# Reordering the Vector engine's tail of the inter-image phase: layer-1 value copies interleaved with score centring, the last high-band norm and the layer-1 query/key split

A Trainium2 kernel in raw Bass, reviewed for correctness before it was run.

## The reference

~~~python
import numpy as np
import jax
import jax.numpy as jnp
def _softmax(x, axis=-1):
    return jax.nn.softmax(x, axis=axis)
def _gelu(x):
    return jax.nn.gelu(x, approximate=True)
def _silu(x):
    return jax.nn.silu(x)
def _sigmoid(x):
    return jax.nn.sigmoid(x)
def _layernorm(x, axis=-1, eps=1e-5):
    m = jnp.mean(x, axis=axis, keepdims=True)
    v = jnp.var(x, axis=axis, keepdims=True)
    return (x - m) / jnp.sqrt(v + eps)
def _scatter_add(tgt, idx, src, axis=0):
    return tgt.at[idx].add(src)
def _segment_sum(src, seg, n):
    return jax.ops.segment_sum(src, seg, n)
kernel_name = 'mk_conv_seq_d2_conv_nchw128_54ff0b'
def setup_inputs(seed: int = 0):
    np.random.seed(seed)
    _w = jnp.asarray
    def _rec_inputs():
        import jax
        import jax.numpy as jnp
        _gk = jax.random.key(seed)
        x = -0.0002928 + 1 * jax.random.normal(jax.random.fold_in(_gk, 1), (8, 128, 64, 64), jnp.float32)
        return x
    x = _rec_inputs()
    def _L0_conv_setup():
        import jax, jax.numpy as jnp
        import numpy as np
        DIM = 128
        HEADS = 8
        K_RATIO = 0.5
        LAYER_SCALE = 0.1
        EPS = 1e-06
        def _group_norm(x, g, b, groups):
            B, C, H, W = x.shape
            xg = x.reshape(B, groups, -1)
            mu = xg.mean(-1, keepdims=True)
            var = xg.var(-1, keepdims=True)
            xn = ((xg - mu) * jax.lax.rsqrt(var + EPS)).reshape(B, C, H, W)
            return xn * g[:, None, None] + b[:, None, None]
        def _conv1x1(x, w):
            return jnp.einsum('oc,bchw->bohw', w, x)
        def _l2norm(t):
            return t / jnp.maximum(jnp.linalg.norm(t, axis=-1, keepdims=True), 1e-12)
        def _sparse_attn(ll, qkv_w, proj_w, g, b):
            B, C, H, W = ll.shape
            N = H * W
            nh = HEADS
            hd = C // nh
            scale = hd ** (-0.5)
            qkv = _conv1x1(ll, qkv_w).reshape(B, 3, nh, hd, N)
            q = jnp.swapaxes(qkv[:, 0], -1, -2)
            k = jnp.swapaxes(qkv[:, 1], -1, -2)
            v = jnp.swapaxes(qkv[:, 2], -1, -2)
            q = _l2norm(q)
            k = _l2norm(k)
            attn = jnp.einsum('bhnd,bhmd->bhnm', q, k) * scale
            attn = jnp.clip(attn, -32.0, 32.0)
            k_num = max(int(N * K_RATIO), 1)
            if k_num < N:
                _, idx = jax.lax.top_k(attn, k_num)
                flat_attn = attn.reshape(-1, N)
                rows = jnp.arange(flat_attn.shape[0])[:, None]
                mask = jnp.zeros(flat_attn.shape, dtype=bool).at[rows, idx.reshape(-1, k_num)].set(True)
                attn = jnp.where(mask.reshape(attn.shape), attn, jnp.float32(-1000000000.0))
            attn = jax.nn.softmax(attn, axis=-1)
            out = jnp.einsum('bhnm,bhmd->bhnd', attn, v)
            out = jnp.swapaxes(out, 2, 3).reshape(B, C, H, W)
            out = _conv1x1(out, proj_w)
            return _group_norm(out, g, b, min(32, C // 4))
        def _high_enhance(h, dw_w, g1, b1, pw_w, g2, b2, alpha):
            C = h.shape[1]
            groups = min(32, C // 8)
            y = jax.lax.conv_general_dilated(h, dw_w, window_strides=(1, 1), padding='SAME', feature_group_count=C, dimension_numbers=('NCHW', 'OIHW', 'NCHW'))
            y = jax.nn.silu(_group_norm(y, g1, b1, groups))
            y = _group_norm(_conv1x1(y, pw_w), g2, b2, groups)
            return h + alpha[0] * y
        def _iwt(ll, lh, hl, hh):
            a = ll - lh - hl + hh
            bq = ll - lh + hl - hh
            c = ll + lh - hl - hh
            d = ll + lh + hl + hh
            B, C, H, W = ll.shape
            row_even = jnp.stack([a, c], axis=-1)
            row_odd = jnp.stack([bq, d], axis=-1)
            h = jnp.stack([row_even, row_odd], axis=3)
            return h.reshape(B, C, 2 * H, 2 * W)
        def _ffn(x, w1, g1, b1, w2, g2, b2):
            d = x.shape[1]
            groups = min(32, d // 4)
            y = _group_norm(_conv1x1(x, w1), g1, b1, groups)
            y = jax.nn.gelu(y, approximate=False)
            return _group_norm(_conv1x1(y, w2), g2, b2, groups)
        key = jax.random.key(seed)
        ks = jax.random.split(key, 18)
        d = DIM
        hd3 = d * 3
        f = lambda k, shape, s=0.05: jax.random.normal(k, shape, dtype=jnp.float32) * s
        return {'x': jax.random.normal(ks[0], (8, d, 64, 64), dtype=jnp.float32), 'qkv_w': f(ks[1], (3 * d, d)), 'proj_w': f(ks[2], (d, d)), 'attn_gn_g': 1.0 + f(ks[3], (d,)), 'attn_gn_b': f(ks[4], (d,)), 'he_dw_w': f(ks[5], (hd3, 1, 3, 3)), 'he_gn1_g': 1.0 + f(ks[6], (hd3,)), 'he_gn1_b': f(ks[7], (hd3,)), 'he_pw_w': f(ks[8], (hd3, hd3)), 'he_gn2_g': 1.0 + f(ks[9], (hd3,)), 'he_gn2_b': f(ks[10], (hd3,)), 'alpha': jnp.array([0.1], dtype=jnp.float32), 'ffn_w1': f(ks[11], (2 * d, d)), 'ffn_gn1_g': 1.0 + f(ks[12], (2 * d,)), 'ffn_gn1_b': f(ks[13], (2 * d,)), 'ffn_w2': f(ks[14], (d, 2 * d)), 'ffn_gn2_g': 1.0 + f(ks[15], (d,)), 'ffn_gn2_b': f(ks[16], (d,))}
    _L0_conv_all = _L0_conv_setup()
    _L0_conv_in = {k: v for k, v in _L0_conv_all.items() if k in ('qkv_w', 'proj_w', 'attn_gn_g', 'attn_gn_b', 'he_dw_w', 'he_gn1_g', 'he_gn1_b', 'he_pw_w', 'he_gn2_g', 'he_gn2_b', 'alpha', 'ffn_w1', 'ffn_gn1_g', 'ffn_gn1_b', 'ffn_w2', 'ffn_gn2_g', 'ffn_gn2_b', )}
    del _L0_conv_all
    def _L1_conv_setup():
        import jax, jax.numpy as jnp
        import numpy as np
        import math
        B, C, H, W = (8, 128, 64, 64)
        R = 16
        key = jax.random.key(seed)
        ks = jax.random.split(key, 10)
        s = 0.05
        return {'x': jax.random.normal(ks[0], (B, C, H, W), dtype=jnp.float32), 'Wq': jax.random.normal(ks[1], (R, C), dtype=jnp.float32) * s, 'bq': jax.random.normal(ks[2], (R,), dtype=jnp.float32) * s, 'Wk': jax.random.normal(ks[3], (R, C), dtype=jnp.float32) * s, 'bk': jax.random.normal(ks[4], (R,), dtype=jnp.float32) * s, 'Wv': jax.random.normal(ks[5], (C, C), dtype=jnp.float32) * s, 'bv': jax.random.normal(ks[6], (C,), dtype=jnp.float32) * s, 'Wo': jax.random.normal(ks[7], (C, C), dtype=jnp.float32) * s, 'bo': jax.random.normal(ks[8], (C,), dtype=jnp.float32) * s, 'gamma': jax.random.normal(ks[9], (1,), dtype=jnp.float32)}
    _L1_conv_all = _L1_conv_setup()
    _L1_conv_in = {k: v for k, v in _L1_conv_all.items() if k in ('Wq', 'bq', 'Wk', 'bk', 'Wv', 'bv', 'Wo', 'bo', 'gamma', )}
    del _L1_conv_all
    return {
        "x": x,
        "L0_conv_qkv_w": _L0_conv_in["qkv_w"],
        "L0_conv_proj_w": _L0_conv_in["proj_w"],
        "L0_conv_attn_gn_g": _L0_conv_in["attn_gn_g"],
        "L0_conv_attn_gn_b": _L0_conv_in["attn_gn_b"],
        "L0_conv_he_dw_w": _L0_conv_in["he_dw_w"],
        "L0_conv_he_gn1_g": _L0_conv_in["he_gn1_g"],
        "L0_conv_he_gn1_b": _L0_conv_in["he_gn1_b"],
        "L0_conv_he_pw_w": _L0_conv_in["he_pw_w"],
        "L0_conv_he_gn2_g": _L0_conv_in["he_gn2_g"],
        "L0_conv_he_gn2_b": _L0_conv_in["he_gn2_b"],
        "L0_conv_alpha": _L0_conv_in["alpha"],
        "L0_conv_ffn_w1": _L0_conv_in["ffn_w1"],
        "L0_conv_ffn_gn1_g": _L0_conv_in["ffn_gn1_g"],
        "L0_conv_ffn_gn1_b": _L0_conv_in["ffn_gn1_b"],
        "L0_conv_ffn_w2": _L0_conv_in["ffn_w2"],
        "L0_conv_ffn_gn2_g": _L0_conv_in["ffn_gn2_g"],
        "L0_conv_ffn_gn2_b": _L0_conv_in["ffn_gn2_b"],
        "L1_conv_Wq": _L1_conv_in["Wq"],
        "L1_conv_bq": _L1_conv_in["bq"],
        "L1_conv_Wk": _L1_conv_in["Wk"],
        "L1_conv_bk": _L1_conv_in["bk"],
        "L1_conv_Wv": _L1_conv_in["Wv"],
        "L1_conv_bv": _L1_conv_in["bv"],
        "L1_conv_Wo": _L1_conv_in["Wo"],
        "L1_conv_bo": _L1_conv_in["bo"],
        "L1_conv_gamma": _L1_conv_in["gamma"],
    }
def reference(x, L0_conv_qkv_w, L0_conv_proj_w, L0_conv_attn_gn_g, L0_conv_attn_gn_b, L0_conv_he_dw_w, L0_conv_he_gn1_g, L0_conv_he_gn1_b, L0_conv_he_pw_w, L0_conv_he_gn2_g, L0_conv_he_gn2_b, L0_conv_alpha, L0_conv_ffn_w1, L0_conv_ffn_gn1_g, L0_conv_ffn_gn1_b, L0_conv_ffn_w2, L0_conv_ffn_gn2_g, L0_conv_ffn_gn2_b, L1_conv_Wq, L1_conv_bq, L1_conv_Wk, L1_conv_bk, L1_conv_Wv, L1_conv_bv, L1_conv_Wo, L1_conv_bo, L1_conv_gamma):
    import jax
    import jax.numpy as jnp
    def _L0_conv_ref(x, qkv_w, proj_w, attn_gn_g, attn_gn_b, he_dw_w, he_gn1_g, he_gn1_b, he_pw_w, he_gn2_g, he_gn2_b, alpha, ffn_w1, ffn_gn1_g, ffn_gn1_b, ffn_w2, ffn_gn2_g, ffn_gn2_b):
        import jax, jax.numpy as jnp
        import numpy as np
        DIM = 128
        HEADS = 8
        K_RATIO = 0.5
        LAYER_SCALE = 0.1
        EPS = 1e-06
        def _group_norm(x, g, b, groups):
            B, C, H, W = x.shape
            xg = x.reshape(B, groups, -1)
            mu = xg.mean(-1, keepdims=True)
            var = xg.var(-1, keepdims=True)
            xn = ((xg - mu) * jax.lax.rsqrt(var + EPS)).reshape(B, C, H, W)
            return xn * g[:, None, None] + b[:, None, None]
        def _conv1x1(x, w):
            return jnp.einsum('oc,bchw->bohw', w, x)
        def _l2norm(t):
            return t / jnp.maximum(jnp.linalg.norm(t, axis=-1, keepdims=True), 1e-12)
        def _sparse_attn(ll, qkv_w, proj_w, g, b):
            B, C, H, W = ll.shape
            N = H * W
            nh = HEADS
            hd = C // nh
            scale = hd ** (-0.5)
            qkv = _conv1x1(ll, qkv_w).reshape(B, 3, nh, hd, N)
            q = jnp.swapaxes(qkv[:, 0], -1, -2)
            k = jnp.swapaxes(qkv[:, 1], -1, -2)
            v = jnp.swapaxes(qkv[:, 2], -1, -2)
            q = _l2norm(q)
            k = _l2norm(k)
            attn = jnp.einsum('bhnd,bhmd->bhnm', q, k) * scale
            attn = jnp.clip(attn, -32.0, 32.0)
            k_num = max(int(N * K_RATIO), 1)
            if k_num < N:
                _, idx = jax.lax.top_k(attn, k_num)
                flat_attn = attn.reshape(-1, N)
                rows = jnp.arange(flat_attn.shape[0])[:, None]
                mask = jnp.zeros(flat_attn.shape, dtype=bool).at[rows, idx.reshape(-1, k_num)].set(True)
                attn = jnp.where(mask.reshape(attn.shape), attn, jnp.float32(-1000000000.0))
            attn = jax.nn.softmax(attn, axis=-1)
            out = jnp.einsum('bhnm,bhmd->bhnd', attn, v)
            out = jnp.swapaxes(out, 2, 3).reshape(B, C, H, W)
            out = _conv1x1(out, proj_w)
            return _group_norm(out, g, b, min(32, C // 4))
        def _high_enhance(h, dw_w, g1, b1, pw_w, g2, b2, alpha):
            C = h.shape[1]
            groups = min(32, C // 8)
            y = jax.lax.conv_general_dilated(h, dw_w, window_strides=(1, 1), padding='SAME', feature_group_count=C, dimension_numbers=('NCHW', 'OIHW', 'NCHW'))
            y = jax.nn.silu(_group_norm(y, g1, b1, groups))
            y = _group_norm(_conv1x1(y, pw_w), g2, b2, groups)
            return h + alpha[0] * y
        def _iwt(ll, lh, hl, hh):
            a = ll - lh - hl + hh
            bq = ll - lh + hl - hh
            c = ll + lh - hl - hh
            d = ll + lh + hl + hh
            B, C, H, W = ll.shape
            row_even = jnp.stack([a, c], axis=-1)
            row_odd = jnp.stack([bq, d], axis=-1)
            h = jnp.stack([row_even, row_odd], axis=3)
            return h.reshape(B, C, 2 * H, 2 * W)
        def _ffn(x, w1, g1, b1, w2, g2, b2):
            d = x.shape[1]
            groups = min(32, d // 4)
            y = _group_norm(_conv1x1(x, w1), g1, b1, groups)
            y = jax.nn.gelu(y, approximate=False)
            return _group_norm(_conv1x1(y, w2), g2, b2, groups)
        x1 = x[:, :, 0::2, 0::2]
        x2 = x[:, :, 1::2, 0::2]
        x3 = x[:, :, 0::2, 1::2]
        x4 = x[:, :, 1::2, 1::2]
        ll = (x1 + x2 + x3 + x4) * 0.5
        lh = (-x1 - x2 + x3 + x4) * 0.5
        hl = (-x1 + x2 - x3 + x4) * 0.5
        hh = (x1 - x2 - x3 + x4) * 0.5
        high = jnp.concatenate([lh, hl, hh], axis=1)
        ll_out = _sparse_attn(ll, qkv_w, proj_w, attn_gn_g, attn_gn_b)
        high_out = _high_enhance(high, he_dw_w, he_gn1_g, he_gn1_b, he_pw_w, he_gn2_g, he_gn2_b, alpha)
        C = ll.shape[1]
        x_rec = _iwt(ll + ll_out, high_out[:, :C], high_out[:, C:2 * C], high_out[:, 2 * C:])
        out = x + LAYER_SCALE * x_rec
        out = out + LAYER_SCALE * _ffn(out, ffn_w1, ffn_gn1_g, ffn_gn1_b, ffn_w2, ffn_gn2_g, ffn_gn2_b)
        return out
    def _L1_conv_ref(x, Wq, bq, Wk, bk, Wv, bv, Wo, bo, gamma):
        import jax, jax.numpy as jnp
        import numpy as np
        import math
        B, C, H, W = (8, 128, 64, 64)
        R = 16
        b, c, h, w = x.shape
        n = h * w
        xf = x.reshape(b, c, n)
        q = jnp.einsum('rc,bcn->bnr', Wq, xf) + bq
        k = jnp.einsum('rc,bcn->brn', Wk, xf) + bk[:, None]
        v = jnp.einsum('oc,bcn->bon', Wv, xf) + bv[:, None]
        scale = 1.0 / math.sqrt(R)
        attn = jax.nn.softmax(jnp.einsum('bnr,brm->bnm', q, k) * scale, axis=-1)
        out = jnp.einsum('bcm,bnm->bcn', v, attn)
        out = jnp.einsum('oc,bcn->bon', Wo, out) + bo[:, None]
        out = gamma[0] * out + xf
        return out.reshape(b, c, h, w)
    def _gn(v, G=32, eps=1e-5):
        B_, C_, H_, W_ = v.shape
        g = v.reshape(B_, G, C_ // G, H_, W_)
        m = jnp.mean(g, axis=(2, 3, 4), keepdims=True)
        s = jnp.var(g, axis=(2, 3, 4), keepdims=True)
        return ((g - m) / jnp.sqrt(s + eps)).reshape(v.shape)
    def _ln_c(v, eps=1e-6):
        m = jnp.mean(v, axis=1, keepdims=True)
        s = jnp.var(v, axis=1, keepdims=True)
        return (v - m) / jnp.sqrt(s + eps)
    def _ln_t(v, eps=1e-5):
        m = jnp.mean(v, axis=-1, keepdims=True)
        s = jnp.var(v, axis=-1, keepdims=True)
        return (v - m) / jnp.sqrt(s + eps)
    def _to_tokens(v):
        B_, C_, H_, W_ = v.shape
        return v.reshape(B_, C_, H_ * W_).transpose(0, 2, 1)
    def _from_tokens(t, like):
        B_, C_, H_, W_ = like.shape
        return t.transpose(0, 2, 1).reshape(B_, C_, H_, W_)
    x = _L0_conv_ref(x, L0_conv_qkv_w, L0_conv_proj_w, L0_conv_attn_gn_g, L0_conv_attn_gn_b, L0_conv_he_dw_w, L0_conv_he_gn1_g, L0_conv_he_gn1_b, L0_conv_he_pw_w, L0_conv_he_gn2_g, L0_conv_he_gn2_b, L0_conv_alpha, L0_conv_ffn_w1, L0_conv_ffn_gn1_g, L0_conv_ffn_gn1_b, L0_conv_ffn_w2, L0_conv_ffn_gn2_g, L0_conv_ffn_gn2_b)
    x = _L1_conv_ref(x, L1_conv_Wq, L1_conv_bq, L1_conv_Wk, L1_conv_bk, L1_conv_Wv, L1_conv_bv, L1_conv_Wo, L1_conv_bo, L1_conv_gamma)
    return x
_drawn_inputs = setup_inputs
def setup_inputs(seed=0):
    import zlib
    import numpy as np
    out = dict(_drawn_inputs(seed))
    spreads = {}
    factors = {'L0_conv_attn_gn_g': 8.0,
     'L0_conv_attn_gn_b': 8.0,
     'L0_conv_he_dw_w': 4.254,
     'L0_conv_he_gn1_g': 8.0,
     'L0_conv_he_gn1_b': 8.0,
     'L0_conv_he_pw_w': 3.919,
     'L0_conv_he_gn2_g': 8.0,
     'L0_conv_he_gn2_b': 8.0,
     'L0_conv_ffn_gn1_g': 8.0,
     'L0_conv_ffn_gn1_b': 8.0,
     'L0_conv_ffn_gn2_g': 8.0,
     'L0_conv_ffn_gn2_b': 8.0,
     'L1_conv_Wq': 8.0,
     'L1_conv_bq': 8.0,
     'L1_conv_Wk': 8.0,
     'L1_conv_bk': 64.0,
     'L1_conv_Wv': 8.0,
     'L1_conv_bv': 8.0,
     'L1_conv_Wo': 8.0,
     'L1_conv_bo': 45.222}
    for name, (base, spread) in spreads.items():
        noise = np.random.default_rng([zlib.crc32(name.encode()), seed]).standard_normal(out[name].shape)
        drawn = base * np.exp(spread * noise) if base else spread * noise
        out[name] = jnp.asarray(drawn.astype(out[name].dtype))
    for name, factor in factors.items():
        out[name] = (out[name] * factor).astype(out[name].dtype)
    return out
~~~

## The kernel before

This version deadlocked:

~~~text
DeadlockException: Deadlock detected!
simulate(): machine quiescent with 36 timeline(s) still parked — deadlock:
  core 0 I-13708: parked on DeviceAcquire { device: Engine { engine: Activation, component: WAIT_STAGE }, role: OTHER, parts: DeviceParts { mask: 65535, mode: 0 } }
  core 0 I-13708: parked on SemWait { wait: SyncWait { sync_type: semaphore, id: 124, ant_name: Some("s_S"), wait_mode: sem_ge_reg, wait_value: None, wait_reg: Some("Activation_tmp_13705") }, receive_overhead_ns: 8 }
  core 0 I-13710: parked on DeviceAcquire { device: Engine { engine: Activation, component: WAIT_STAGE }, role: OTHER, parts: DeviceParts { mask: 65535, mode: 0 } }
  core 0 I-21112: parked on SemWait { wait: SyncWait { sync_type: semaphore, id: 125, ant_name: Some("s_eva"), wait_mode: sem_ge_reg, wait_value: None, wait_reg: Some("DVE_tmp_21109") }, receive_overhead_ns: 7 }
  core 0 I-21114: parked on DeviceAcquire { device: Engine { engine: DVE, component: WAIT_STAGE }, role: OTHER, parts: DeviceParts { mask: 65535, mode: 0 } }
  core 0 I-21115: parked on DeviceAcquire { device: Engine { engine: DVE, component: WAIT_STAGE }, role: OTHER, parts: DeviceParts { mask: 65535, mode: 0 } }
  core 0 I-21116: parked on DeviceAcquire { device: Engine { engine: DVE, component: WAIT_STAGE }, role: OTHER, parts: DeviceParts { mask: 65535, mode: 0 } }
  core 0 I-21118: parked on DeviceAcquire { device: Engine { engine: DVE, component: WAIT_STAGE }, role: OTHER, parts: DeviceParts { mask: 65535, mode: 0 } }
[cut]
~~~

Parts that the change does not touch are left out, as marked.

~~~python
import concourse.bass as bass
from concourse import mybir
from contextlib import ExitStack
import numpy as np
from collections import namedtuple
B, C, H, W = 8, 128, 64, 64
N1 = H * W
HH = H // 2
N0 = HH * HH
NH, HD = 8, 16
KEEP = N0 // 2
NT = N0 // 128
PAIRS = NH // 2
R = 16
MT1 = N1 // 128
NCH = N1 // 512
TERMS = [(0, 0), (0, 1), (0, 2), (1, 0), (1, 1), (2, 0)]
KS = 16 * len(TERMS)
KA = KS + 3
COUNTS = 3
BISECT = 32
NPE = 1
ROOT = 0.338444 * 2.0 ** -64
GAIN = [6600.0, 10500.0]
def shares(*rest):
    return [[[4 * g + i for i in range(4) if (k, g) not in rest] for g in range(2)] for k in range(COUNTS)]
ON_ACT = [[shares((1, 1)) for h in range(NH)], [shares() for h in range(NH)]]
ON_DVE = [[[[[i for i in range(4 * g, 4 * g + 4) if i not in c[g]] for g in range(2)] for c in t[h]] for h in range(NH)]
# ... lines 29 to 37 left out
ACT_RUN, DVE_RUN = [running(t) for t in ON_ACT], [running(t) for t in ON_DVE]
# ... lines 39 to 41 left out
V_BQK, V_BV, V_BO, V_ALPHA, V_GAMMA, NVEC = 20, 21, 22, 23, 24, 25
GN_CH = [4, 12, 12, 8, 4]
GN_BLK = [1, 3, 3, 2, 1]
GN_G = [V_AG, V_H1G, V_H2G, V_F1G, V_F2G]
GN_B = [V_AB, V_H1B, V_H2B, V_F1B, V_F2B]
GN_IND = [0, 1, 1, 4, 0]
# ... lines 48 to 67 left out
def dwt_attention_kernel(nc, x, qkvT, projT, dw, pwT, w1T, w2T, qk1T, wv, woT, vec, cst, cstT, out,
                         images=B, taps=None):
    fp32, bf16, u32 = mybir.dt.float32, mybir.dt.bfloat16, mybir.dt.uint32
    ALU, ACT, AX = mybir.AluOpType, mybir.ActivationFunctionType, mybir.AxisListType
    ctx = ExitStack()
    with ctx:
        def sb(name, shape, dt=fp32):
            return ctx.enter_context(nc.sbuf_tensor(name, shape, dt))
        def sem(name):
            return ctx.enter_context(nc.semaphore(name))
        scr0 = nc.dram_tensor("scr0", [3, 128, 2, N0], bf16, kind="Internal").ap()
        scr1 = nc.dram_tensor("scr1", [3, 32, N1], bf16, kind="Internal").ap()
        scrL = nc.dram_tensor("scrL", [3, 128, N0], fp32, kind="Internal").ap()
        scrX = nc.dram_tensor("scrX", [B, 128, N1], fp32, kind="Internal").ap()
        scrO = nc.dram_tensor("scrO", [NH, HD, N0], fp32, kind="Internal").ap()
        scrD = nc.dram_tensor("scrD", [NH, N0], fp32, kind="Internal").ap()
# ... lines 84 to 107 left out
        ON = sb("ON", [128, 4, 128])
        XR = sb("XR", [128, 2, 512])
        YO = sb("YO", [128, 2, 512])
        PAD = sb("PAD", [128, 3, HH + 2, HH + 2])
        VT = sb("VT", [128, NT, NH, HD + 1])
        OT = sb("OT", [128, 2, 256])
        OD = sb("OD", [128, 2, 8])
        ODR = sb("ODR", [128, 2, 8])
        OX = sb("OX", [128, 256])
        SUM = sb("SUM", [128, 2, NT])
        CA = sb("CA", [128, 2, NT])
        CD = sb("CD", [128, 2, NT])
        T = sb("T", [128, 2, NT])
        EC = sb("EC", [128, 2, NT])
        FL = sb("FL", [128, 2, NT])
        AE = sb("AE", [128, NT, 2])
        M8 = sb("M8", [128, NT, 2, 8])
        RK = sb("RK", [128, NT, 2, 8])
        OFF = sb("OFF", [128, NT, 2, 8])
        LAST = sb("LAST", [128, NT])
        TS = sb("TS", [128, 2, NT])
        TF = sb("TF", [128, 2, NT])
        TR = sb("TR", [128, 2, NT])
        LO = sb("LO", [128, NT])
        HI = sb("HI", [128, NT])
        TN = sb("TN", [128, NT])
        CB = sb("CB", [128, NT])
        MK = sb("MK", [128, 2, NT], u32)
        TP = sb("TP", [128, 2, 3, NT], bf16)
        TPT = sb("TPT", [24, 2, 128], bf16)
        FOUND = sb("FOUND", [128, 2, 1])
        FOUNDI = sb("FOUNDI", [1, 1], mybir.dt.int32)
        SSM = sb("SSM", [128, 128])
        RN = sb("RN", [128, 128])
        BN, BH = sb("BN", [128, 16, 6]), sb("BH", [128, 6, 6])
        MV, MVH = sb("MV", [128, 2, 2]), sb("MVH", [128, 3, 2])
        ST, STH = sb("ST", [128, 2, 2]), sb("STH", [128, 3, 2])
        GG, GGH = sb("GG", [32, 2]), sb("GGH", [32, 2])
        GV, GVH = sb("GV", [32, 2]), sb("GVH", [32, 2])
        SC, SCH = sb("SC", [128, 2]), sb("SCH", [128, 3])
        SH, SHH = sb("SH", [128, 2]), sb("SHH", [128, 3])
        SM, SMH = sb("SM", [128, 2]), sb("SMH", [128, 3])
        NORM = [Norm(True, 3, 0, "g", 7, BN, MV, ST, GG, GV, SC, SH, SM), Norm(False, 2, 0, "u", 5, BH, MVH, STH, GGH, GVH, SCH, SHH, SMH),
                Norm(False, 2, 1, "u", 5, BH, MVH, STH, GGH, GVH, SCH, SHH, SMH), Norm(True, 3, 1, "g", 7, BN, MV, ST, GG, GV, SC, SH, SM),
                Norm(True, 3, 2, "g", 7, BN, MV, ST, GG, GV, SC, SH, SM)]
        MX = sb("MX", [128, 2, 4, 8])
        MM = sb("MM", [128, 4])
        MR = sb("MR", [128, 4])
        MP = sb("MP", [128, 3, 4], bf16)
        MPT = sb("MPT", [12, 128], bf16)
        RD = sb("RD", [128, 4])
# ... lines 159 to 164 left out
        JA, JD = work[:, 12:14, :], work[:, 2:4, :]
        JKA = places(4, 1).bitcast(bf16).rearrange("p (a n) -> p a n", a=2)
        JK0 = places(12, 1).bitcast(bf16).rearrange("p (a n) -> p a n", a=2)
        JKD = places(5, 1).bitcast(bf16).rearrange("p (a n) -> p a n", a=2)
# ... lines 169 to 171 left out
        BEYOND = places(2, 1).bitcast(bf16)[:, 0:NT * 64].rearrange("p (t i j) -> p t i j", i=8, j=8)
        Xin, DW = places(0, 4), work[:, 4:6, :]
        SQ, RE = places(0, 2), places(0, 2).rearrange("p (k c) -> p k c", c=128)
        DN, Y = work[:, 0:3, :], work[:, 3:6, :]
        PT = places(6, 3).bitcast(bf16).rearrange("p (a n) -> p a n", a=3)
        LL, QK = places(9, 1), places(10, 2)
        w_v, w_oT = arena[:, 0, 0:128], arena[:, 0, 128:256]
        XQ, DL, GA = units(0, 4), arena[:, 4:7, :], units(7, 1)
        DL0, X1 = units(4, 1), units(12, 4)
        OC, OB = units(5, 1), units(6, 1)
        HF = units(4, 8).rearrange("p (o n) -> p o n", o=2)
# ... lines 183 to 185 left out
        PS = ctx.enter_context(nc.psum_tensor("PS", [128, 8, 512], fp32))
# ... lines 187 to 402 left out
        def _(pe):
# ... lines 404 to 838 left out
            def between(f, n, fin, opn):
# ... lines 840 to 854 left out
                def group(g):
                    N = NORM[g]
# ... lines 857 to 868 left out
                def ungroup(g):
                    N = NORM[g]
# ... lines 871 to 896 left out
                def qk1():
# ... lines 898 to 904 left out
                    last.then_inc(s["q1"], 1)
                def values1(k):
                    if not fin:
                        return
# ... lines 909 to 1052 left out
                score0(0)
                values1(0)
                score0(1)
                values1(1)
                score0(2)
                values1(2)
                score0(3)
                score0(4)
                values1(3)
                score0(5)
                group(2)
                values1(4)
                score0(6)
                values1(5)
                ungroup(2)
                score0(7)
                values1(6)
                values1(7)
            pe.wait_ge(s["w"], 16 * 12)
            mm(PS[:, 0, 0:128], w_v[:, :], w_oT[:, :], start=True, stop=True)
# ... lines 1073 to 1085 left out
        def _(act):
            A = nc.scalar.activation
# ... lines 1088 to 1097 left out
            def slots(b, l0, l1):
# ... lines 1099 to 1127 left out
                def expo(h, mt):
                    if not head(h):
                        return
                    G = (b * NH + h) * NT + mt
# ... lines 1132 to 1135 left out
                def half_e(h, mt, c):
                    if not head(h):
                        return
                    G = (b * NH + h) * NT + mt
# ... lines 1140 to 1528 left out
        def _(dve):
            V = nc.vector
# ... lines 1531 to 1534 left out
            def slots(b, l0, l1):
# ... lines 1536 to 1691 left out
                def half_m(h, mt, c):
                    if not head(h):
                        return
                    G = (b * NH + h) * NT + mt
# ... lines 1696 to 1701 left out
                def mix(h, t):
                    if not l0 or h != NH - 1:
                        return
                    D = [DL[:, o, :] for o in range(3)]
# ... lines 1706 to 2083 left out
            def between(f, n, fin, opn):
                def centre0(g):
                    if not (fin and opn):
                        return
# ... lines 2088 to 2105 left out
                def moments(g):
                    N = NORM[g]
# ... lines 2108 to 2118 left out
                def variance(g):
                    N = NORM[g]
# ... lines 2121 to 2128 left out
                def scales(g):
                    N = NORM[g]
# ... lines 2131 to 2139 left out
                        .then_inc(s["gs" if N.fin else "hs"], 1)
                def add0(k):
                    if not fin:
                        return
                    dve.wait_ge(s["dll"], f + 1)
                    dve.wait_ge(s["xg"], f * 4 + k + 1)
                    V.tensor_tensor(pixels(X1, k), pixels(XQ, k), DL0.rearrange("p (y x) -> p y x", x=HH), ALU.add).then_inc(s["x1"], 1)
                def ffn1(k):
                    if not fin:
                        return
                    o, c8 = divmod(k, 8)
                    dve.wait_ge(s["hc"], f * 16 + k + 1)
                    ch.did(V.bn_stats(BN[:, k, :], HF[:, o, 512 * c8:512 * c8 + 512]))
                    mark["bn"] = ch.n
                def ffn2(k):
                    if not fin:
                        return
                    dve.wait_ge(s["f2c"], f * 8 + k + 1)
                    ch.did(V.bn_stats(BN[:, k, :], F2[:, 512 * k:512 * k + 512]))
                    mark["bn"] = ch.n
                def add2(q):
                    if not fin:
                        return
                    dve.wait_ge(s["f2n"], f * 4 + q + 1)
                    v = X1[:, N0 * q:N0 * q + N0]
                    V.tensor_tensor(v, v, F2[:, N0 * q:N0 * q + N0], ALU.add).then_inc(s["x2"], 1)
                def part1(t):
                    if not fin:
                        return
                    if t == 1:
                        dve.wait_ge(s["p10"], f + 1)
                        V.tensor_tensor(Q1, Q1, PT1[:, 0, :], ALU.subtract).then_inc(s["r11"], 1)
                    else:
                        dve.wait_ge(s["p11"], f + 1)
                        V.tensor_tensor(PT1[:, 2, :], Q1, PT1[:, 1, :], ALU.subtract).then_inc(s["p12"], 1)
                def values1(k):
                    if not fin:
                        return
                    dve.wait_ge(s["v1p"], f * 8 + k + 1)
                    V.tensor_copy(V1[:, 4 * k:4 * k + 4, 0:128], PS[:, 2 + k % 2, :].rearrange("p (m c) -> p m c", c=128))\
                        .then_inc(s["v1c"], 1)
                def clamp():
                    if not opn:
                        return
                    dve.wait_ge(s["ss"], n + 1)
                    V.tensor_scalar(SSM[:, :], PS[:, 4, 0:128], 1e-24, None, ALU.max).then_inc(s["ssm"], 1)
                def norms():
                    if not opn:
                        return
                    dve.wait_ge(s["ssm"], n + 1)
                    y, t = RN[:, :], JA[:, 1, 0:128]
                    ch.link(V.tensor_scalar(y.bitcast(u32), SSM[:, :].bitcast(u32), 1, 0x7FFFFFFF, ALU.logical_shift_right, ALU.bitwise_xor))
                    ch.link(V.tensor_scalar(y, y, ROOT, None, ALU.mult))
                    for step in range(3):
                        ch.link(V.tensor_tensor(t, y, y, ALU.mult))
                        ch.link(V.scalar_tensor_tensor(t, t, -0.5, SSM[:, :], ALU.mult, ALU.mult))
                        ch.link(V.scalar_tensor_tensor(y, t, 1.5, y, ALU.add, ALU.mult))
                    dve.sem_inc(s["rn"], 1)
                def normal(i):
                    if not opn:
                        return
                    dve.wait_ge(s["rb"], n * 4 + i + 1)
                    dve.wait_ge(s["qkc"], n * 4 + i + 1)
                    v = QK[:, 512 * i:512 * i + 512]
                    V.tensor_tensor(v, v, PS[:, 4, :], ALU.mult).then_inc(s["qn"], 1)
                def part0(t, g):
                    if not opn:
                        return
                    v = QK[:, N0 * g:N0 * g + N0]
                    if t == 1:
                        dve.wait_ge(s["p0"], n * 2 + g + 1)
                        V.tensor_tensor(v, v, PT[:, 0, N0 * g:N0 * g + N0], ALU.subtract).then_inc(s["r1"], 1)
                    else:
                        dve.wait_ge(s["p1"], n * 2 + g + 1)
                        V.tensor_tensor(PT[:, 2, N0 * g:N0 * g + N0], v, PT[:, 1, N0 * g:N0 * g + N0], ALU.subtract)\
                            .then_inc(s["p2"], 1)
                def taps(k, t):
                    if not opn:
                        return
                    v = PAD[:, k, t // 3:t // 3 + HH, t % 3:t % 3 + HH]
                    w = w_dw[:, 9 * k + t:9 * k + t + 1]
                    o = Y[:, k, :].rearrange("p (y x) -> p y x", x=HH)
                    if t == 0:
                        dve.wait_ge(s["pad"], (n + 1) * 3)
                        ch.did(V.tensor_scalar(o, v, w, None, ALU.mult))
                    else:
                        ch.wait(tap[k])
                        ch.did(V.scalar_tensor_tensor(o, v, w, o, ALU.mult, ALU.add))
                    tap[k] = ch.n
                    if t == 8:
                        ch.wait()
                        dve.sem_inc(s["dc%d" % k], 1)
                def conv(k, h):
                    if not opn:
                        return
                    if k < NPE:
                        dve.wait_ge(s["cv"], n * (2 * NPE) + 2 * k + h + 1)
                    else:
                        ch.wait(tap[k])
                    V.bn_stats(BH[:, 2 * k + h, :], PS[:, 5 + h, :] if k < NPE else Y[:, k, 512 * h:512 * h + 512]).then_inc(s["bc"], 1)
                    if k == 2 and h == 1:
                        dve.wait_ge(s["bc"], (n + 1) * 6)
                        ch.step()
                        mark["bh"] = ch.n
                def points(o, h):
                    if not opn:
                        return
                    dve.wait_ge(s["pw"], n * 6 + 2 * o + h + 1)
                    V.bn_stats(BH[:, 2 * o + h, :], PS[:, 5 + h, :]).then_inc(s["bw"], 1)
                    if o == 2 and h == 1:
                        dve.wait_ge(s["bw"], (n + 1) * 6)
                        ch.step()
                        mark["bh"] = ch.n
                taps(2, 0)
                taps(1, 0)
                taps(2, 1)
                taps(2, 2)
                taps(1, 1)
                taps(2, 3)
                heads_out()
                taps(2, 4)
                proj(0)
                proj(1)
                moments(0)
                taps(1, 2)
                variance(0)
                scales(0)
                taps(1, 3)
                add0(0)
                add0(1)
                add0(2)
                clamp()
                add0(3)
                norms()
                ffn1(0)
                taps(1, 4)
                conv(0, 0)
                ffn1(4)
                ffn1(2)
                ffn1(5)
                ffn1(3)
                ffn1(6)
                ffn1(7)
                ffn1(9)
                taps(1, 5)
                ffn1(1)
                ffn1(8)
                ffn1(11)
                ffn1(10)
                ffn1(12)
                ffn1(13)
                taps(1, 6)
                ffn1(14)
                ffn1(15)
                moments(3)
                normal(0)
                variance(3)
                taps(2, 5)
                scales(3)
                normal(1)
                taps(1, 7)
                taps(2, 6)
                taps(1, 8)
                conv(0, 1)
                taps(2, 7)
                conv(1, 0)
                taps(2, 8)
                conv(1, 1)
                conv(2, 0)
                conv(2, 1)
                moments(1)
                ffn2(0)
                variance(1)
                normal(2)
                scales(1)
                ffn2(2)
                ffn2(4)
                ffn2(1)
                normal(3)
                part0(1, 0)
                points(0, 0)
                ffn2(3)
                ffn2(6)
                part0(2, 0)
                points(0, 1)
                part0(1, 1)
                ffn2(5)
                ffn2(7)
                points(1, 0)
                moments(4)
                variance(4)
                points(1, 1)
                scales(4)
                part0(2, 1)
                add2(0)
                add2(1)
                add2(2)
                add2(3)
                points(2, 0)
                points(2, 1)
                part1(1)
                centre0(0)
                moments(2)
                part1(2)
                values1(0)
                values1(1)
                values1(2)
                values1(3)
                values1(4)
                values1(5)
                values1(6)
                values1(7)
                variance(2)
                centre0(1)
                scales(2)
                ch.wait()
            ch = Chain(dve, s["dset"])
            ch.did(V.memset(VT[:, :, :, HD:HD + 1], 1.0))
            ch.did(V.memset(PS[:, 7, 0:256], 0.0))
            ch.did(V.memset(KP1[KS:KA, :], 1.0))
            ch.did(V.memset(PAD[:, :, :, :], 0.0))
            ch.did(V.memset(mhalf[:, :], -0.5))
            ch.did(V.memset(V1[:, :, 128:129], 1.0))
            for name, n in (("pv1", 3), ("e1", 1), ("mr", 1), ("on", 1), ("mt", 1), ("mpt", 1), ("mq", 48), ("nt", 1), ("y1", 2),
                            ("out0", 16), ("out1", 16)):
                dve.sem_inc(s[name], n)
            dve.wait_ge(s["w"], 16 * 12)
            ch.did(V.tensor_copy(identb[:, :], ident))
            ch.did(V.tensor_scalar(w_dw[:, :], w_dw[:, :], 0.5, None, ALU.mult))
            ch.did(V.tensor_scalar(w_qkv[:, :], w_qkv[:, :], 0.5, None, ALU.mult))
            for c, n in ((V_AG, 2), (V_F2G, 2), (V_H2G, 6)):
                ch.did(V.tensor_scalar(vecs[:, c:c + n], vecs[:, c:c + n], 0.1, None, ALU.mult))
            ch.wait()
            ch.did(V.tensor_scalar(vecs[:, V_H2G:V_H2G + 6], vecs[:, V_H2G:V_H2G + 6], vecs[:, V_ALPHA:V_ALPHA + 1], None, ALU.mult))
            dve.wait_ge(s["ws"], 1)
            ch.link(V.tensor_tensor(gbo[:, :], PS[:, 1, 0:1], vecs[:, V_BO:V_BO + 1], ALU.add))
            ch.link(V.tensor_tensor(gbo[:, :], gbo[:, :], vecs[:, V_GAMMA:V_GAMMA + 1], ALU.mult))
            assert ch.n == DSET, ch.n
            between(0, 0, False, True)
            slots(0, True, False)
            with dve.Fori(1, images - 1) as b:
                between(b - 1, b, True, True)
                slots(b, True, True)
            between(images - 2, images - 1, True, True)
            slots(images - 1, True, True)
            between(images - 1, images, True, False)
            slots(images, False, True)
        @block.gpsimd
        def _(pool):
            G = nc.gpsimd
            TT = G.tensor_tensor
            def power(f, n, fin, opn, g):
                N = NORM[g]
                if not (fin if N.fin else opn):
                    return
                pool.wait_ge(s[N.sem + "3"], (f if N.fin else n) * N.per + N.at + 1)
                TT(N.gg[:, 1:2], N.gv[:, 0:1], mhalf[0:32, 0:1], ALU.pow).then_inc(s[N.sem + "4"], 1)
            def between(f, n, fin, opn):
                pool.sem_clear(s["pimg"])
                def pixels(v, u, c):
                    return v.rearrange("p (y a x c) -> p y a x c", a=2, x=HH, c=2)[:, :, u, :, c]
                def square(v):
                    return v.rearrange("p (y x) -> p y x", x=HH)
                def pairs(k):
                    if not opn:
                        return
                    x1, x2, x3, x4 = (pixels(Xin, u, c) for u, c in ((0, 0), (1, 0), (0, 1), (1, 1)))
                    if k == 0:
                        pool.wait_ge(s["xin"], (n + 1) * 32)
                        if fin:
                            pool.wait_ge(s["ca"], done_before(ACT_RUN, f + 1, True))
                            pool.wait_ge(s["cd"], done_before(DVE_RUN, f + 1, True))
                        TT(square(DW[:, 0, :]), x1, x2, ALU.add).then_inc(s["pimg"], 1)
                    elif k == 1:
                        pool.wait_ge(s["pimg"], 1)
                        TT(x1, x2, x1, ALU.subtract).then_inc(s["pimg"], 1)
                    elif k == 2:
                        TT(square(DW[:, 1, :]), x3, x4, ALU.add).then_inc(s["pimg"], 1)
                    else:
                        pool.wait_ge(s["pimg"], 3)
                        TT(x3, x4, x3, ALU.subtract).then_inc(s["pimg"], 1)
                def bands(k):
                    if not opn:
                        return
                    d2, d3 = pixels(Xin, 0, 0), pixels(Xin, 0, 1)
                    if k == 0:
                        pool.wait_ge(s["pimg"], 4)
                        if fin:
                            pool.wait_ge(s["st"], (f * NH + NH - 1) * NT)
                        TT(LL, DW[:, 0, :], DW[:, 1, :], ALU.add).then_inc(s["ll"], 1)
                        return
                    o = PAD[:, k - 1, 1:HH + 1, 1:HH + 1]
                    if k == 1:
                        need(pool, s["cv"], n * (2 * NPE))
                        need(pool, s["bc"], n * 6)
                        last = TT(o, square(DW[:, 1, :]), square(DW[:, 0, :]), ALU.subtract)
                    elif k == 2:
                        last = TT(o, d2, d3, ALU.add)
                    else:
                        last = TT(o, d3, d2, ALU.subtract)
                    last.then_inc(s["pad"], 1)
                def repeat():
                    if not opn:
                        return
                    pool.wait_ge(s["rn"], n + 1)
                    pool.sem_inc(s["pimg"], 1)
                    G.tensor_copy(RE.rearrange("p k (h d) -> p (k h) d", d=HD),
                                  RN[:, :].unsqueeze(2).to_broadcast([128, 128, HD])).then_inc(s["re"], 1)
                def key_ones():
                    if not opn:
                        return
                    pool.wait_ge(s["p2"], (n + 1) * 2)
                    pool.wait_ge(s["vt"], (n + 1) * 2)
                    pool.sem_inc(s["pimg"], 1)
                    G.memset(QK0[KS:KA, :, 1, :], 1.0).then_inc(s["kon"], 1)
                pairs(0)
                pairs(1)
                pairs(2)
                pairs(3)
                bands(0)
                bands(1)
                bands(2)
                bands(3)
                power(f, n, fin, opn, 0)
                repeat()
                power(f, n, fin, opn, 3)
                power(f, n, fin, opn, 1)
                power(f, n, fin, opn, 4)
                key_ones()
                power(f, n, fin, opn, 2)
            pool.wait_ge(s["dset"], DSET)
            for k in range(NPE):
                TT(diag[:, 9 * k:9 * k + 9, :], ident.unsqueeze(1).to_broadcast([128, 9, 128]),
                   w_dw[:, 9 * k:9 * k + 9].unsqueeze(2).to_broadcast([128, 9, 128]), ALU.mult).then_inc(s["dgl"], 1)
            between(0, 0, False, True)
            with pool.Fori(1, images - 1) as b:
                between(b - 1, b, True, True)
            between(images - 2, images - 1, True, True)
            between(images - 1, images, True, False)
DSET = 15
OUTS = (NH - 1) * 128 + 64
_SHAPE = (B, C, H, W)
def laid_out(inputs):
    f = {k: np.asarray(v) for k, v in inputs.items()}
    L0 = {k[8:]: v for k, v in f.items() if k.startswith("L0_conv_")}
    L1 = {k[8:]: v for k, v in f.items() if k.startswith("L1_conv_")}
    c = np.ascontiguousarray
    def cols(v):
        return v.reshape(-1, 128).T
    bqk = np.tile(np.concatenate([L1["bq"], L1["bk"]]), 4).reshape(128, 1)
    vec = np.concatenate([
        cols(L0["attn_gn_g"]), cols(L0["attn_gn_b"]), cols(L0["he_gn1_g"]), cols(L0["he_gn1_b"]),
        cols(L0["he_gn2_g"]), cols(L0["he_gn2_b"]), cols(L0["ffn_gn1_g"]), cols(L0["ffn_gn1_b"]),
        cols(L0["ffn_gn2_g"]), cols(L0["ffn_gn2_b"]), bqk, cols(L1["bv"]), cols(L1["bo"]),
        np.broadcast_to(L0["alpha"].reshape(1, 1), (128, 1)), np.broadcast_to(L1["gamma"].reshape(1, 1), (128, 1))], axis=1)
    p = np.arange(128)
    ind = np.zeros((128, 6, 32), np.float32)
    for k, (blk, per) in enumerate(((0, 4), (0, 12), (1, 12), (2, 12), (0, 8), (1, 8))):
        ind[p, k, (blk * 128 + p) // per] = 1
    head = np.zeros((128, 8), np.float32)
    head[p, p // HD] = 1
    win = np.broadcast_to(np.concatenate([np.arange(8) + 0.5, -8.5 - np.arange(8)]).astype(np.float32), (128, 16))
    cst = np.concatenate([np.eye(128, dtype=np.float32), head, win, ind.reshape(128, -1)], axis=1)
    return {
        "x": c(f["x"].reshape(B, C, N1)), "qkvT": c(L0["qkv_w"].T), "projT": c(L0["proj_w"].T),
        "dw": c(L0["he_dw_w"].reshape(3, 128, 9).transpose(1, 0, 2).reshape(128, 27)),
        "pwT": c(L0["he_pw_w"].T.reshape(3, 128, 384).transpose(1, 0, 2)), "w1T": c(L0["ffn_w1"].T),
        "w2T": c(L0["ffn_w2"].T.reshape(2, 128, 128).transpose(1, 0, 2)),
        "qk1T": c(np.concatenate([L1["Wq"], L1["Wk"]]).T), "wv": c(L1["Wv"]), "woT": c(L1["Wo"].T),
        "vec": c(vec), "cst": c(cst), "cstT": c(ind.transpose(2, 1, 0)),
    }
def kernel(**inputs):
    import concourse.bacc as _bacc
    from concourse.bass_utils import run_bass_kernel_spmd as _run
    nc = _bacc.Bacc("TRN2", target_bir_lowering=False, num_devices=1)
    arrays = laid_out(inputs)
    args = [nc.dram_tensor(f"in_{k}", a.shape, mybir.dt.float32, kind="ExternalInput").ap() for k, a in arrays.items()]
    out = nc.dram_tensor("out_0", (B, C, N1), mybir.dt.float32, kind="ExternalOutput").ap()
    dwt_attention_kernel(nc, *args, out)
    r = _run(nc, [{f"in_{k}": a for k, a in arrays.items()}], core_ids=[0])
    return r.results[0]["out_0"].reshape(_SHAPE)
~~~

## The change

Between two images the kernel finishes layer 0 of image f, prepares layer 1 of f, and already starts head-0 scores of image n. The Vector engine's list for this phase now drains the layer-1 value products from their two PSUM banks in the rhythm in which TensorE issues them. `values1(0..3)` come before the first centring step, `values1(4..5)` follow `variance(2)`, and `values1(6..7)` close the phase. This lets TensorE keep alternating score and value matmuls, and lets the last group norm complete in the middle of them.

~~~diff
--- before.py
+++ after.py
@@ -2336,23 +2336,23 @@
                 add2(2)
                 add2(3)
                 points(2, 0)
                 points(2, 1)
+                values1(0)
+                values1(1)
                 part1(1)
+                values1(2)
+                values1(3)
                 centre0(0)
                 moments(2)
                 part1(2)
-                values1(0)
-                values1(1)
-                values1(2)
-                values1(3)
+                variance(2)
                 values1(4)
                 values1(5)
+                centre0(1)
+                scales(2)
                 values1(6)
                 values1(7)
-                variance(2)
-                centre0(1)
-                scales(2)
                 ch.wait()
             ch = Chain(dve, s["dset"])
             ch.did(V.memset(VT[:, :, :, HD:HD + 1], 1.0))
             ch.did(V.memset(PS[:, 7, 0:256], 0.0))
~~~

## The check

The check is the build for the chip, then a run in the instruction-level simulator with its race detector on. The run must end, and the outputs must be finite and agree with the reference within bounds. The ways it can end:

A. it passes
B. a data race: two accesses to the same memory (SBUF, PSUM or DRAM) that nothing orders, a PSUM bank conflict among them
C. a semaphore race: a wait that different increments can meet, or an increment or clear that is not ordered with a wait and can change what the wait sees
D. deadlock or hang: instructions wait on each other for ever, whether the build finds the cycle, the simulator stops, or the run times out
E. NaN or inf turns up in an output or on the way
F. wrong values: finite, but they differ from the reference by more than the check allows
G. a read of memory that was never written or still holds another tile's data, or an access out of bounds
H. the build refuses the kernel: no space, an operand or instruction that the hardware rules do not allow, or a check of the builder such as low-precision accumulation
I. the chip stops the program with an error

## The review, before the run

**What moved.** Without the eight `values1` calls, the Vector order is the same before and after: `part1(1)`, `centre0(0)`, `moments(2)`, `part1(2)`, `variance(2)`, `centre0(1)`, `scales(2)`. `values1` contains one wait, `dve.wait_ge(s["v1p"], f * 8 + k + 1)`, and one increment of `v1c`. It makes no `ch` call, so every Chain count and the `mark` values are unchanged. Each index 0..7 is still called once in ascending order, so `v1p` and `v1c` still match over all trips.

**Why the old order stopped.** Value products use `PS[:, 2 + k % 2, :]`, two banks, so TensorE's `values1(2)` should need the copy of `values1(0)`. TensorE issues `score0(3)` after `values1(2)`. The Vector engine sat in `centre0(0)`, ahead of every copy. The report fits, if `eva` marks ScalarE's score evacuation: Vector parked on `s_eva`, ScalarE on `s_S`. A second cycle lay behind it: TensorE's `values1(6)` follows `ungroup(2)`, which needs `variance(2)`, which stood after the copy of `values1(7)`.

**New order against TensorE, step by step.**
- Copies 0 and 1 need only `score0(0)`, `values1(0)`, `score0(1)`, `values1(1)`. This is safe if two score slots are free.
- Copy 2 needs TensorE's `values1(2)`, which needs copy 0: done.
- Copy 3 needs `score0(3)`, `score0(4)` and `values1(3)`, which needs copy 1: done.
- `centre0(0)`, taken as tiles 0..3, needs `score0(3)`, already issued by then.
- `variance(2)` needs `group(2)`, which follows `score0(5)` and needs `moments(2)`, already issued on Vector.
- Copies 4 and 5 need TensorE's `values1(4)` and `values1(5)`, hence copies 2 and 3: done.
- `centre0(1)` needs `score0(7)`, behind `ungroup(2)`. That needs Pool's `power(..., 2)`, which needs `variance(2)`: issued. Pool's preceding `key_ones` waits on `p2` and `vt`; the Vector part of that, `part0(2, 1)`, is earlier.
- `scales(2)` needs `ungroup(2)`: passed. Copies 6 and 7 need copies 4 and 5: done.

Both visible cycles are gone.

**Edge trips.** In `between(0, 0, False, True)`, `values1`, `part1` and `centre0` return at once, and the norm-2 sequence keeps its order. In the last trip (`opn` false) only value copies and `part1` remain, and they do not wait on each other in the visible code.

**Memory.** V1 has its ones column written once at start (`V1[:, :, 128:129]`), so it should not be shared scratch. The copies write columns 0:128 only. `part1` touches Q1 and PT1. Reads of banks 2 and 3 follow `v1p`. Reuse of those banks depends on TensorE's hidden `v1c` wait, and the old deadlock is consistent with that wait being there. The closing `ch.wait()` does not cover copies 6 and 7, but those are published through `v1c`, as before.

**Numerics and operands.** No expression, shape or dtype changes.

**Least trusted place.** ScalarE's hidden order around the score evacuations. If it waits for `r11` before its first evacuation and only one score slot exists, copies 0 and 1 before `part1(1)` would close a new cycle. If it waits for `hs` of norm 2 before evacuating tile 7, `centre0(1)` before `scales(2)` would hang. The norm-2 PSUM bank against `score0(7)`, and the layer-1 slots after this phase, are also hidden. The previous run probably stopped before reaching them, so a latent race there would appear only now.

Chances: A 64%, B 11%, C 3%, D 13%, E 1%, F 5%, G 2%, H 1%, I 0%.

Forecast: A

## The result

The version passed the check.

## Why

**What the pair of runs decides.** The two versions differ only in the order of one Vector-engine list. The old order deadlocked; the new one ended within bounds with the race detector on. So the order of this list was part of the cycle that stopped the old run.

**First cycle, old order.**
- On Vector, `centre0(0)` stands before `values1(0)`.
- On TensorE, `values1(2)` stands before `score0(3)`.
- The copies read `PS[:, 2 + k % 2, :]`, so product 2 lands in the bank that copy 0 must empty.
- If `centre0(0)` needs the evacuated score of `score0(3)`, Vector waits for ScalarE, ScalarE for TensorE's score, and TensorE for a copy later in Vector's own list.

The report agrees: Activation is parked on `s_S` and DVE on `s_eva`. The wait in `values1` names `v1p`, so the printed DVE wait is not in a value copy. The new order puts copies 0 to 3 before `centre0(0)`. Copy 3 also implies that TensorE has passed `score0(4)`.

**Second cycle, also in the old order, not shown by its run.** On Vector, `values1(6)` stood before `variance(2)`. On TensorE, `ungroup(2)` stands before `values1(6)`. Pool's `power` for norm 2 waits on `s[N.sem + "3"]`, presumably raised by `variance(2)`, and `ungroup(2)` presumably waits on `power`. Vector at copy 6 would then have waited for a product behind its own later `variance(2)`. The new order puts `variance(2)` before copy 4 and `scales(2)` before copy 6.

**What a slip would cost.**
- `moments(2)` moved behind `values1(4)` would probably hang: TensorE has `group(2)` before `values1(4)`, and `group(2)` presumably uses what `moments(2)` makes.
- Leaving `variance(2)` after `values1(6)` would keep the second cycle.
- Swapping copies 0 and 1 would raise `v1c` for the wrong bank, so that, if TensorE's left-out wait counts copies, it could overwrite bank 2 before it is read.

None of these was run.

**Counts.** `values1` runs for f = 0 to 7, eight copies each: 64 waits against `f * 8 + k + 1`, the last for 64, and 64 increments of `v1c`. Each k is called once, in ascending order, as before. `values1` makes no `ch` call, so the Chain numbers and marks do not move.

**Memory.** Each copy waits for its product through `v1p`. Reuse of its bank presumably rests on a TensorE wait on `v1c`, which would be in the lines left out. Overwriting V1 against the previous image's readers would be ordered by TensorE's own order if those readers are matmuls. The race detector reported nothing on either.

**Not settled.** The working lines of `centre0`, `score0`, `moments`, `group`, `variance`, `ungroup` and ScalarE's evacuations are left out, so where `s_eva` is awaited, how many score banks there are, and which instruction closed the first cycle are inferences. That `part1(1)` may stand after two copies without blocking ScalarE is shown only by the run ending.

## On a chip

The Trainium skill's page "PSUM — Partial Sum Buffer" says that two engines on one bank and quadrant at once raise a collision error instead of stalling, so on a chip the two-bank handover must hold under real engine timing, which the simulator pass does not measure. The increments sit on the copies themselves (`.then_inc(s["v1c"], 1)`), but TensorE's matching wait would be in lines left out, and nothing shown is a chip run.

## The review in hindsight

The review was right. The deciding step was merging Vector's new list with TensorE's list entry by entry: copies 0 to 3 before `centre0(0)`, and `variance(2)` before the copies that stand behind `ungroup(2)`. It also named a second cycle behind the first, which a review that stopped at the reported one would have missed.

It could have used the report a little more firmly. It noted "Vector parked on `s_eva`, ScalarE on `s_S`" and, elsewhere, that the one wait in `values1` is on `v1p`, but it did not join the two. Together they place Vector outside the copies and point to the first cycle rather than the second.

One check was thin. For V1 it said that it "should not be shared scratch" and that the copies write columns 0:128 only; whether the previous image's readers of V1 are done before the copies overwrite it was not named as a question. The pass shows no fault there.

## What to carry to other kernels

When one engine's list drains a two-bank ring that another engine fills between other work, merge the two lists: copy k must come before anything on the draining engine that needs work the filler does after product k+2. Do the same for every other chain between the two engines, here a norm with a step on Pool, because removing the reported cycle can leave a second one behind it. If a move changes only order, check that each copy is still called once and in ascending order, so that the semaphore counts keep naming the right bank.
